# A change to a kernel

A Trainium2 kernel in raw Bass. Each change is traced through the code before it is run; then its result is given, and at the end why.

## The inputs

From the reference program:

~~~python
kernel_name = 'mk_cond_seq_d1_seqx_r4_e2ad25'
~~~

The reference program's inputs, by name, type and shape:

~~~text
x: float32 [2, 1024, 256]
itok_B_34_63: int32 [2]
fside_Bx16xSxS_0: float32 [2, 16, 1024, 1024]
mask_Bx1xSxS_bk0: bool [2, 1, 1024, 1024]
L0_cond_W_ada: float32 [256, 512]
L0_cond_b_ada: float32 [512]
L0_cond_Wq: float32 [256, 256]
L0_cond_bq: float32 [256]
L0_cond_Wk: float32 [256, 256]
L0_cond_bk: float32 [256]
L0_cond_Wv: float32 [256, 256]
L0_cond_bv: float32 [256]
L0_cond_Wo: float32 [256, 256]
L0_cond_bo: float32 [256]
L0_cond_W1: float32 [256, 1024]
L0_cond_b1: float32 [1024]
L0_cond_W2: float32 [1024, 256]
L0_cond_b2: float32 [256]
L0_cond_g2: float32 [256]
L0_cond_beta2: float32 [256]
~~~

## The kernel

This version passes the check below. Parts that the changes do not touch are left out, as marked.

~~~python
import math
from contextlib import ExitStack
import numpy as np
import concourse.bass as bass
from concourse import mybir
P = 128
B, S, D, H, F = 2, 1024, 256, 16, 1024
HD = D // H
U = B * H
T = S // P
DC = D // P
FC = F // P
HALF = T // 2
GT = 4
GN = GT * P
NG = S // GN
QK = 2 * DC
LOTS = ((0, 0, GT), (0, GT, T), (1, 0, T))
LEAD = 2
VW = 32
QUADS = 4
QW = S // QUADS
PARTS = 3
Q_STACK = ((0, 0, 3), (3, 0, 3), (6, 0, 2))
K_STACK = ((0, 0, 2), (2, 0, 2), (4, 0, 3), (7, 2, 3))
STACK_LOADS = 16 * (len(Q_STACK) + len(K_STACK))
RESIDUES = 4
QK_BANKS = (2, 3, 6)
MASK_LOTS = ((1, 1, 2, 1), (1, 1, 1, 0), (1, 1, 2, 1), (1, 1, 0, 1))
STAGED = 4
EPS = 1e-5
MASKED = -3.0e38
NO_KEY = 1.5e38
PE_MASKED = (6,)
POOL_MASKED = [t for t in range(T) if t not in PE_MASKED]
ACT_TILES = (2, 5)
PT_BANKS = (4, 5, 7)
ACT_SAVES = [(t, half) for t in range(T) for half in range(2 if t in ACT_TILES else 1)]
DVE_SAVES = [(t, 1) for t in range(T) if t not in ACT_TILES]
MAGIC = 1.5 * 2.0**23
# ... lines 41 to 43 left out
PI_BELOW = 3.1415925
# ... lines 45 to 49 left out
ALU = mybir.AluOpType
ACT = mybir.ActivationFunctionType
def layer_kernel(nc, a, out):
    q_parts = nc.dram_tensor("q_parts", (B, PARTS, HD, H, S), BF16, kind="Internal").ap()
    k_parts = nc.dram_tensor("k_parts", (B, PARTS, HD, H, S), BF16, kind="Internal").ap()
    x1_dram = nc.dram_tensor("x1_dram", (B, S, D), F32, kind="Internal").ap()
    ctx = ExitStack()
    with ctx:
        def sb(name, shape, dt=F32):
            return ctx.enter_context(nc.sbuf_tensor(name, shape, dt))
        def sem(name):
            return ctx.enter_context(nc.semaphore(name))
        def as_row(name, n):
            return a[name].rearrange("(o n) -> o n", o=1).broadcast_to([P, n])
        def as_columns(name):
            return a[name].rearrange("(c p) -> p c", p=P)
        def as_chunks(name):
            return a[name].rearrange("(c p) n -> p c n", p=P)
        early = ctx.enter_context(ExitStack())
        def early_sb(name, shape, dt=F32):
            return early.enter_context(nc.sbuf_tensor(name, shape, dt))
        ident, ident_bf = sb("ident", [P, P]), sb("ident_bf", [P, P], BF16)
        v_all = sb("v_all", [P, U, T, HD])
        ctx_all = sb("ctx_all", [P, B, T, D])
        q_st = sb("q_st", [P, 2, S], BF16)
        k_st = sb("k_st", [P, 2, S], BF16)
        v_st = sb("v_st", [P, 2, T, VW])
        raw_ctx = sb("raw_ctx", [P, QW])
        neg_max = sb("neg_max", [P, 2, T])
        inv_sum = sb("inv_sum", [P, QW // P, QUADS])
        cols = sb("cols", [P, 2 * FC + 2 * DC])
        t_i, t_bf = sb("t_i", [P, B], I32), sb("t_bf", [P, B], BF16)
        w_o = early_sb("w_o", [P, DC, D])
        w_1 = early_sb("w_1", [P, DC, F])
        w_2 = early_sb("w_2", [P, FC, D])
        neg_mask = early_sb("neg_mask", [P, B, T, S], BF16)
        ring = early_sb("ring", [P, T, S])
        big = early_sb("big", [P, 2, T, S])
        b_o_row = early_sb("b_o_row", [P, D])
        odd_parts = early_sb("odd_parts", [P, QK, PARTS, GN], BF16)
        banks = ctx.enter_context(nc.psum_tensor("banks", [P, 8, 512], F32))
        big_words = big[:, :, :, :].rearrange("p a t s -> p (a t s)")
        taken = [0]
        def carve(*shape, dt=F32):
            n = int(np.prod(shape)) // {U8: 4, BF16: 2}.get(dt, 1)
            flat = big_words[:, taken[0]:taken[0] + n]
            taken[0] += n
            assert taken[0] <= 2 * T * S
            if dt != F32:
                flat = flat.bitcast(dt)
            if len(shape) == 1:
                return flat
            names = "abc"[:len(shape)]
            sizes = dict(zip(names[1:], shape[1:]))
            return flat.rearrange(f"p ({' '.join(names)}) -> p {' '.join(names)}", **sizes)
        def over(row, n):
            return row.rearrange("p (o k) -> p o k", o=1).broadcast_to([P, n, row.shape[-1]])
        x1 = ctx_all
        mask_u8 = [carve(T, S, dt=U8) for _ in range(B)]
        w_q, w_k, w_v = (carve(DC, D) for _ in range(3))
        w_ada = carve(DC, 2 * D)
        w_q_by_dim, w_k_by_dim = (w_ada[:, c, :].rearrange("p (k n) -> p k n", k=DC) for c in range(DC))
        mod = carve(B, 2 * D)
        silu_wide = carve(DC * B, P)
        assert taken[0] == T * S
        qk_parts = [carve(QK, PARTS, GN, dt=BF16), odd_parts]
        xT = [carve(DC, GN) for _ in range(NG)]
        residue = [carve(GN) for _ in range(RESIDUES)]
        idle_tile = odd_parts[:, 0, 0, :]
        b_v = carve(D)
        b_ada = carve(2 * D)
        small = carve(32)
        freqs, b_q, b_k, b_qs = small[:, 0:1], small[:, 1:3], small[:, 3:5], small[:, 5:7]
        t_f, t_q, t_hi, t_lo = small[:, 8:10], small[:, 10:12], small[:, 12:14], small[:, 14:16]
        angle, turns, silu, e_neg = small[:, 16:20], small[:, 20:24], small[:, 24:28], small[:, 28:32]
        stats = carve(B, T, 6)
        mean_var = carve(B, T, 2)
        rstd = carve(B, T)
        consts_in, w_in, ffn_w_in = sem("consts_in"), sem("w_in"), sem("ffn_w_in")
        x_in_ready = [sem(f"x_in_ready{b}") for b in range(B)]
        x1_b_o_ready, x1_saved = sem("x1_b_o_ready"), sem("x1_saved")
        early_in, w_ada_in, b_ada_in = sem("early_in"), sem("w_ada_in"), sem("b_ada_in")
        idle_set = sem("idle_set")
        mask_in, mask_done = [sem(f"mask_in{b}") for b in range(B)], sem("mask_done")
        angle_ready, sin_ready, en_ready = sem("angle_ready"), sem("sin_ready"), sem("en_ready")
        silu_ready, ada_ready = sem("silu_ready"), sem("ada_ready")
        var_ready, std_ready, x1_ready = sem("var_ready"), sem("std_ready"), sem("x1_ready")
        xT_ready, xT_saved = sem("xT_ready"), sem("xT_saved")
        qk_ready, by_dim_ready = sem("qk_ready"), sem("by_dim_ready")
        part1_ready, residue_ready, part2_ready = sem("part1_ready"), sem("residue_ready"), sem("part2_ready")
        part3_ready = [sem(f"part3_ready_{engine}") for engine in ("dve", "pool")]
        parts_saved = [[sem(f"parts_saved{s}_{n}") for n in range(QK)] for s in range(2)]
        v_ready, v_saved, b_qs_ready = sem("v_ready"), sem("v_saved"), sem("b_qs_ready")
        dve_step, pool_step, fixed_ready = sem("dve_step"), sem("pool_step"), sem("fixed_ready")
        bias_in = [sem(f"bias_in{t}") for t in range(T)]
        shifted = sem("shifted")
# ... lines 146 to 150 left out
        def load_bias(sp, u, t):
            sp.dma_start(ring[:, t, :], a["bias"][u, t * P:(t + 1) * P, :]).then_inc(bias_in[t], 16)
        def load_stacks(sp, u, parity):
            for src, dst, stack in ((q_parts, q_st, Q_STACK), (k_parts, k_st, K_STACK)):
                for slot, first, end in stack:
                    rows = slice(slot * HD, (slot + end - first) * HD)
                    sp.dma_start(dst[rows, parity, :],
                                 src[bass.ds(u // H, 1), first:end, :, bass.ds(u % H, 1), :]
                                 .rearrange("b a d h s -> (b a d) (h s)"))\
                      .then_inc(stacks_in[parity], 16)
        def stored_parts(groups):
            return 16 * groups
        def by_dim_columns(name):
            return a[name].rearrange("(h c d) -> d h c", c=DC, d=HD // DC)
        def wait_third(engine, m):
            by_pool = m // QK == B * NG - 1
            engine.wait_ge(part3_ready[by_pool], (m % QK if by_pool else m) + 1)
        def b_qk(n):
            return (b_qs, b_k)[n // DC][:, n % DC:n % DC + 1]
        early_loads = [(t_i[:, :], as_row("itok", B)), (freqs, a["freqs"].rearrange("(p o) -> p o", o=1))]
        const_loads = [
            (ident[:, :], a["ident"]), (b_q, by_dim_columns("bq")),
            (b_k, by_dim_columns("bk")), (b_v, as_row("bv", D)), (b_o_row[:, :], as_row("bo", D)),
        ]
        b_1, b_1s = cols[:, 0:FC], cols[:, FC:2 * FC]
        g_2, beta_2 = cols[:, 2 * FC:2 * FC + DC], cols[:, 2 * FC + DC:]
        ffn_loads = [
            (w_o[:, :, :], as_chunks("Wo")), (w_1[:, :, :], as_chunks("W1")), (w_2[:, :, :], as_chunks("W2")),
            (b_1, as_columns("b1")),
            (g_2, as_columns("g2")), (beta_2, as_columns("beta2")),
        ]
        def project_v(pe, k):
            for i in range(2):
                pe.wait_ge(v_saved, 2 * k + i + 1)
                for j in range(2):
                    t = 2 * i + j
                    for kc in range(DC):
                        last = nc.tensor.matmul(banks[:, 4 + i, j * D:(j + 1) * D],
                                                xT[k % 2][:, kc, t * P:(t + 1) * P], w_v[:, kc, :],
                                                start=(kc == 0), stop=(kc == DC - 1))
                last.then_inc(v_ready, 1)
        def save_v(dve, k):
            b, g = divmod(k, NG)
            for i in range(2):
                dve.wait_ge(v_ready, 2 * k + i + 1)
                kt = g * GT + 2 * i
                nc.vector.tensor_tensor(
                    v_all[:, b * H:(b + 1) * H, kt:kt + 2, :].rearrange("p h t d -> p t h d"),
                    banks[:, 4 + i, :].rearrange("p (t h d) -> p t h d", t=2, h=H),
                    over(b_v, 2).rearrange("p t (h d) -> p t h d", h=H),
                    ALU.add).then_inc(v_saved, 1)
        def wait_apart(engine, *waits):
            targets = [(semaphore, engine.to_reg(value)) for semaphore, value in waits]
            engine.wait_ge(consts_in, 16 * len(const_loads))
            for semaphore, register in targets:
                engine.wait_ge(semaphore, register)
        def scores(pe, u, parity, t, b):
# ... lines 208 to 211 left out
            if t in PE_MASKED:
                for c in range(S // 512):
                    nc.tensor.matmul(banks[:, s + c, :], ident_bf[:, :],
                                     neg_mask[:, b, t, c * 512:(c + 1) * 512], start=True, stop=False)
            for c in range(S // 512):
                last = nc.tensor.matmul(banks[:, s + c, :], q_st[:, parity, t * P:(t + 1) * P],
                                        k_st[:, parity, c * 512:(c + 1) * 512],
                                        start=t not in PE_MASKED, stop=True)
            last.then_inc(scores_ready, 1)
        def shift(dve, u, parity, t):
            s = 2 * (t % 2)
            if t in PE_MASKED:
                in_ring = (bias_in[t], 16 * u + 16)
            else:
                in_ring = (masked, len(POOL_MASKED) * u + POOL_MASKED.index(t) + 1)
            wait_apart(dve, (scores_ready, T * u + t + 1), in_ring)
            nc.vector.tensor_tensor_reduce(
                out=ring[:, t, :], in0=banks[:, s:s + 2, :].rearrange("p b n -> p (b n)"),
                in1=ring[:, t, :], scale=-1.0, scalar=NO_KEY, op0=ALU.add, op1=ALU.min,
                accum_out=neg_max[:, parity, t:t + 1]).then_inc(shifted, 1)
        def exponentials(act, u, parity, t):
            act.wait_ge(shifted, LEAD + T * u + t + 1)
            act.activation(ring[:, t, :], ring[:, t, :], ACT.Exp, scale=-1.0,
                           bias=neg_max[:, parity, t:t + 1]).then_inc(probs_ready, 1)
        block = ctx.enter_context(nc.Block())
        @block.sync
        def _(sp):
            for dst, src in early_loads:
                sp.dma_start(dst, src, allow_slow_non_contiguous=True).then_inc(early_in, 16)
            def load_x(b):
                sp.dma_start(x1[:, b, :, :], a["x"][b, :, :].rearrange("(t p) d -> p t d", p=P))\
                  .then_inc(x_in_ready[b], 16)
            def load_mask(b):
                sp.dma_start(mask_u8[b], a["mask"][b, :, :].rearrange("(t p) k -> p t k", p=P))\
                  .then_inc(mask_in[b], 16)
            load_x(0)
            sp.dma_start(w_ada, as_chunks("W_ada")).then_inc(w_ada_in, 16)
            sp.dma_start(b_ada, as_row("b_ada", 2 * D), allow_slow_non_contiguous=True).then_inc(b_ada_in, 16)
            for w, name in ((w_q, "Wq"), (w_k, "Wk"), (w_v, "Wv")):
                sp.dma_start(w, as_chunks(name)).then_inc(w_in, 16)
            for dst, src in const_loads:
                sp.dma_start(dst, src, allow_slow_non_contiguous=True).then_inc(consts_in, 16)
            load_x(1)
            load_mask(0)
            load_mask(1)
            def store_x1(k):
                b, g = divmod(k, NG)
                sp.wait_ge(x1_b_o_ready, k + 1)
                sp.dma_start(x1_dram[b, g * GN:(g + 1) * GN, :].rearrange("(c p) d -> p c d", p=P),
                             x1[:, b, g * GT:(g + 1) * GT, :]).then_inc(x1_saved, 16)
            for k in range(B * NG):
                b, g = divmod(k, NG)
                if k == NG:
                    for s in range(2):
                        for n in range(QK):
                            sp.wait_ge(parts_saved[s][n], stored_parts(NG // 2))
                    load_stacks(sp, 0, 0)
                if k == NG + 1:
                    load_stacks(sp, 1, 1)
                    store_x1(k)
                for n in range(QK):
                    if k == B * NG - 1:
                        sp.wait_ge(pt_ready[1], T + n + 1)
                        load_bias(sp, 1, n)
                    wait_third(sp, QK * k + n)
                    dst = (q_parts, k_parts)[n // DC]
                    dims = slice(n % DC * (HD // DC), (n % DC + 1) * (HD // DC))
                    sp.dma_start(dst[b, :, dims, :, g * GN:(g + 1) * GN].rearrange("a d h s -> (d h) a s"),
                                 qk_parts[k % 2][:, n, :, :]).then_inc(parts_saved[k % 2][n], 16)
                    if n == 1 and k < B * NG - 1:
                        store_x1(k)
        @block.gpsimd
        def _(pool):
            pool.memset(idle_tile, 0.0).then_inc(idle_set, 1)
            pool.memset(v_st[:, :, :, :], 0.0).then_inc(pool_step, 1)
            pool.wait_ge(pool_step, 1)
            pool.memset(v_st[:, :, :, HD:HD + 1], 1.0)
            pool.wait_ge(consts_in, 16 * len(const_loads))
            pool.tensor_copy(ident_bf[:, :], ident[:, :]).then_inc(fixed_ready, 1)
            pool.wait_ge(x1_ready, NG)
            for dst, src in ffn_loads:
                pool.dma_start(dst, src, allow_slow_non_contiguous=True).then_inc(ffn_w_in, 16)
        @block.scalar
        def _(act):
            act.wait_ge(angle_ready, 1)
            act.activation(silu, angle, ACT.Sin).then_inc(sin_ready, 1)
            act.wait_ge(sin_ready, 1)
            act.activation(e_neg, silu, ACT.Exp, scale=-1.0).then_inc(en_ready, 1)
            def deviation(lot):
                b, first, end = LOTS[lot]
                act.wait_ge(var_ready, lot + 1)
                act.activation(rstd[:, b, first:end], mean_var[:, b, first:end, 1], ACT.Sqrt)\
                   .then_inc(std_ready, 1)
            deviation(0)
            act.wait_ge(w_in, 16 * 3)
            act.wait_ge(ada_ready, B)
            act.activation(w_q_by_dim.rearrange("p k (d h) -> p k d h", h=H),
                           w_q.rearrange("p k (h d) -> p k d h", h=H), ACT.Copy, scale=HD ** -0.5)\
              .then_inc(by_dim_ready, 1)
            act.activation(w_k_by_dim.rearrange("p k (d h) -> p k d h", h=H),
                           w_k.rearrange("p k (h d) -> p k d h", h=H), ACT.Copy).then_inc(by_dim_ready, 1)
            def copy_xT(k):
                act.wait_ge(xT_ready, k + 1)
                for c in range(DC):
                    act.activation(xT[k % 2][:, c, :], banks[:, c, :], ACT.Copy).then_inc(xT_saved, 1)
            def convert_masks(k, lot):
                first = sum(map(sum, MASK_LOTS[:k])) + sum(MASK_LOTS[k][:lot])
                for i in range(first, first + MASK_LOTS[k][lot]):
                    if i % T == 0:
                        act.wait_ge(mask_in[i // T], 16)
                    act.activation(neg_mask[:, i // T, i % T, :], mask_u8[i // T][:, i % T, :], ACT.Copy,
                                   scale=MASKED).then_inc(mask_done, 1)
            def second_part(k, n):
                m = QK * k + n
                act.wait_ge(residue_ready, len(QK_BANKS) + m + 1)
                act.activation(qk_parts[k % 2][:, n, 1, :], residue[m % RESIDUES], ACT.Copy)\
                   .then_inc(part2_ready, 1)
            assert sum(map(sum, MASK_LOTS)) == T * B
            deviation(1)
            copy_xT(0)
            act.wait_ge(b_qs_ready, 1)
            for k in range(B * NG):
                b, g = divmod(k, NG)
                for n in range(QK):
                    act.wait_ge(qk_ready, QK * k + n + 1)
                    if k >= 2:
                        act.wait_ge(parts_saved[k % 2][n], stored_parts(k // 2))
                    act.activation(qk_parts[k % 2][:, n, 0, :], banks[:, QK_BANKS[(QK * k + n) % len(QK_BANKS)], :], ACT.Identity,
                                   bias=b_qk(n)).then_inc(part1_ready, 1)
                    if n > 0:
                        second_part(k, n - 1)
                    if k == B * NG - 1 and n == 2:
                        exponentials(act, 0, 0, 0)
                    if 0 < n < QK - 1:
                        convert_masks(k, n - 1)
                if k + 1 < B * NG:
                    copy_xT(k + 1)
                convert_masks(k, 2)
                second_part(k, QK - 1)
                if k == 0:
                    deviation(2)
# ... lines 353 to 359 left out
        def _(dve):
            steps = [0]
            def step(instruction):
                instruction.then_inc(dve_step, 1)
                steps[0] += 1
                dve.wait_ge(dve_step, steps[0])
# ... lines 366 to 368 left out
            dve.wait_ge(early_in, 16 * len(early_loads))
            step(nc.vector.tensor_copy(t_f, t_i[:, :]))
            step(nc.vector.tensor_scalar(t_q, t_f, 0.01, None, ALU.mult))
            step(nc.vector.tensor_copy(t_bf[:, :], t_q))
            step(nc.vector.tensor_tensor(t_lo, t_q, t_bf[:, :], ALU.subtract))
            step(nc.vector.scalar_tensor_tensor(t_hi, t_bf[:, :], -100.0, t_f, ALU.mult, ALU.add))
            step(nc.vector.scalar_tensor_tensor(t_hi, t_lo, -100.0, t_hi, ALU.mult, ALU.add))
            step(nc.vector.scalar_tensor_tensor(t_q, t_hi, 0.01, t_q, ALU.mult, ALU.add))
            for c in range(DC):
                step(nc.vector.tensor_scalar(angle[:, c * B:(c + 1) * B], t_q, 4000.0, freqs,
                                             ALU.mult, ALU.mult))
            step(nc.vector.tensor_scalar(turns, angle, 1 / (2 * math.pi), None, ALU.mult))
            step(nc.vector.tensor_scalar(turns[:, B:], turns[:, B:], 0.25, None, ALU.add))
            step(nc.vector.tensor_scalar(turns, turns, MAGIC, None, ALU.add))
            step(nc.vector.tensor_scalar(turns, turns, -MAGIC, None, ALU.add))
            for part in (TWO_PI_1, TWO_PI_2, TWO_PI_3):
                step(nc.vector.scalar_tensor_tensor(angle, turns, -part, angle, ALU.mult, ALU.add))
            step(nc.vector.tensor_scalar(angle[:, B:], angle[:, B:], math.pi / 2, None, ALU.add))
            nc.vector.tensor_scalar(angle, angle, PI_BELOW, -PI_BELOW, ALU.min, ALU.max)\
              .then_inc(angle_ready, 1)
            def moments(b, tiles):
                dve.wait_ge(x_in_ready[b], 16)
                for t in tiles:
                    last = nc.vector.bn_stats(stats[:, b, t, :], x1[:, b, t, :])
                return last
            def variance(lot):
                b, first, end = LOTS[lot]
                for t in range(first, end):
                    last = nc.vector.bn_aggr(mean_var[:, b, t, :], stats[:, b, t, :])
                step(last)
                nc.vector.tensor_scalar(mean_var[:, b, first:end, 1], mean_var[:, b, first:end, 1], EPS, None,
                                        ALU.add).then_inc(var_ready, 1)
            step(moments(0, range(GT)))
            dve.wait_ge(en_ready, 1)
            step(nc.vector.tensor_scalar(e_neg, e_neg, 1.0, None, ALU.add))
            step(nc.vector.reciprocal(e_neg, e_neg))
            step(nc.vector.tensor_tensor(silu, silu, e_neg, ALU.mult))
            nc.vector.tensor_copy(silu_wide, silu.rearrange("p (c o) -> p c o", o=1)
                                  .broadcast_to([P, DC * B, P])).then_inc(silu_ready, 1)
            variance(0)
            step(moments(0, range(GT, T)))
            def modulation(b):
                dve.wait_ge(ada_ready, b + 1)
                dve.wait_ge(b_ada_in, 16)
                step(nc.vector.tensor_tensor(mod[:, b, :], banks[:, 6 + b, :], b_ada, ALU.add))
                step(nc.vector.tensor_scalar(mod[:, b, 0:D], mod[:, b, 0:D], 1.0, None, ALU.add))
            def invert_deviation(lot):
                b, first, end = LOTS[lot]
                dve.wait_ge(std_ready, lot + 1)
                step(nc.vector.reciprocal(rstd[:, b, first:end], rstd[:, b, first:end]))
            def scale_x1(k):
                b, g = divmod(k, NG)
                for t in range(g * GT, (g + 1) * GT):
                    last = nc.vector.scalar_tensor_tensor(
                        x1[:, b, t, :], x1[:, b, t, :], mean_var[:, b, t, 0:1], mod[:, b, 0:D],
                        ALU.subtract, ALU.mult)
                step(last)
            def shift_x1(k):
                b, g = divmod(k, NG)
                for t in range(g * GT, (g + 1) * GT):
                    last = nc.vector.scalar_tensor_tensor(
                        x1[:, b, t, :], x1[:, b, t, :], rstd[:, b, t:t + 1], mod[:, b, D:2 * D],
                        ALU.mult, ALU.add)
                last.then_inc(x1_ready, 1)
            def third_part(k, n):
                m = QK * k + n
                dve.wait_ge(part2_ready, m + 1)
                nc.vector.tensor_tensor(qk_parts[k % 2][:, n, 2, :], residue[m % RESIDUES],
                                        qk_parts[k % 2][:, n, 1, :], ALU.subtract).then_inc(part3_ready[0], 1)
            invert_deviation(0)
            modulation(0)
            scale_x1(0)
            shift_x1(0)
            variance(1)
            dve.wait_ge(consts_in, 16 * len(const_loads))
            nc.vector.tensor_scalar(b_qs, b_q, HD ** -0.5, None, ALU.mult).then_inc(b_qs_ready, 1)
            for k in range(B * NG):
                b, g = divmod(k, NG)
                if k == 0:
                    invert_deviation(1)
                    scale_x1(1)
                    shift_x1(1)
                elif k < B * NG - 1:
                    scale_x1(k + 1)
                for n in range(QK):
                    m = QK * k + n
                    dve.wait_ge(part1_ready, m + 1)
                    if m >= RESIDUES:
                        wait_third(dve, m - RESIDUES)
                    nc.vector.scalar_tensor_tensor(residue[m % RESIDUES], banks[:, QK_BANKS[m % len(QK_BANKS)], :], b_qk(n),
                                                   qk_parts[k % 2][:, n, 0, :], ALU.add, ALU.subtract)\
                      .then_inc(residue_ready, 1)
                    if k < B * NG - 1 and n > 0:
                        third_part(k, n - 1)
                    if k == 0 and n < 2:
                        step(moments(1, range(n * GT, n * GT + GT)))
                    if k == 0 and n == 2:
                        variance(2)
# ... lines 467 to 471 left out
                if k < B * NG - 1:
                    third_part(k, QK - 1)
                if k == 0:
                    modulation(1)
                    invert_deviation(2)
        @block.tensor
        def _(pe):
            pe.sem_inc(xT_saved, DC)
            def idle_matmuls(count):
                for _ in range(count):
                    nc.tensor.matmul(banks[:, 5, :], idle_tile[:, 0:P], idle_tile, start=True, stop=True)
            pe.wait_ge(idle_set, 1)
            pe.wait_ge(early_in, 16 * len(early_loads))
            idle_matmuls(18)
            pe.wait_ge(silu_ready, 1)
            pe.wait_ge(w_ada_in, 16)
            for i in range(B):
                for c in range(DC):
                    last = nc.tensor.matmul(banks[:, 6 + i, :], silu_wide[:, c * B + i, :], w_ada[:, c, :],
                                            start=(c == 0), stop=(c == DC - 1))
                last.then_inc(ada_ready, 1)
            idle_matmuls(8)
            pe.wait_ge(consts_in, 16 * len(const_loads))
            def transpose_x1(k):
                b, g = divmod(k, NG)
                pe.wait_ge(x1_ready, k + 1)
                pe.wait_ge(xT_saved, DC * k + DC)
                for c in range(DC):
                    for i in range(GT):
                        last = nc.tensor.transpose(banks[:, c, i * P:(i + 1) * P],
                                                   x1[:, b, g * GT + i, c * P:(c + 1) * P], ident[:, :])
                last.then_inc(xT_ready, 1)
            transpose_x1(0)
            idle_matmuls(4)
            pe.wait_ge(w_in, 16 * 3)
            for k in range(B * NG):
                for n in range(QK):
                    w, c = (w_q_by_dim, w_k_by_dim)[n // DC], n % DC
                    if k == 0 and n % DC == 0:
                        pe.wait_ge(by_dim_ready, n // DC + 1)
                    pe.wait_ge(residue_ready, QK * k + n + 1)
                    for kc in range(DC):
                        if n == 0:
                            pe.wait_ge(xT_saved, DC + DC * k + kc + 1)
                        last = nc.tensor.matmul(banks[:, QK_BANKS[(QK * k + n) % len(QK_BANKS)], :], w[:, kc, c * P:(c + 1) * P],
                                                xT[k % 2][:, kc, :], start=(kc == 0), stop=(kc == DC - 1))
                    last.then_inc(qk_ready, 1)
                    if k == B * NG - 1 and n == 1:
# ... lines 520 to 532 left out
        def pt_bank(half, t):
            return PT_BANKS[(2 * t + half) % 3]
        def wait_half_saved(pe, u, t, half):
            saves, saved = (ACT_SAVES, act_saved) if (t, half) in ACT_SAVES else (DVE_SAVES, dve_saved)
            pe.wait_ge(saved, len(saves) * (u + 1) + saves.index((t, half)) + 1)
        def wait_bank_free(pe, u, t, half):
            if 2 * t + half >= 3:
                wait_half_saved(pe, u, *divmod(2 * t + half - 3, 2))
            else:
                last = max(g for g in range(2 * T) if g % 3 == 2 * t + half)
                wait_half_saved(pe, u - 1, *divmod(last, 2))
        def save_raw(act, u):
            act.wait_ge(pv_done, u + 3)
            act.wait_ge(back_ready, u + 1)
            act.activation(raw_ctx[:, :], banks[:, 6, 0:QW], ACT.Copy).then_inc(raw_saved, 1)
        def back(pe, u):
            pe.wait_ge(raw_saved, u + 2)
            pe.wait_ge(ctx_stored, u + 1)
            for i in range(QW // P):
                last = nc.tensor.transpose(banks[:, 6, i * P:(i + 1) * P],
                                           raw_ctx[:, i * P:(i + 1) * P], ident[:, :])
            last.then_inc(back_ready, 1)
        def invert_sums(dve, u):
            dve.wait_ge(back_ready, u + 2)
            nc.vector.reciprocal(inv_sum[:, :, :], out_back[:, :, :, HD]).then_inc(inv_ready, 1)
        def normalise(dve, u):
            dve.wait_ge(inv_ready, u + 1)
            dst = ctx_all[:, bass.ds(u // H, 1), :, bass.ds((u % H) * HD, HD)]\
                .rearrange("p o (j i) d -> p (o i) j d", i=QW // P)
            nc.vector.tensor_tensor(
                dst, out_back[:, :, :, 0:HD],
                inv_sum[:, :, :].rearrange("p i (j o) -> p i j o", o=1)
                .broadcast_to([P, QW // P, QUADS, HD]),
                ALU.mult).then_inc(ctx_stored, 1)
        def transpose_ctx(pe, k):
            b, g = divmod(k, NG)
            for c in range(DC):
                for i in range(GT):
                    last = nc.tensor.transpose(banks[:, DC * g + c, i * P:(i + 1) * P],
                                               ctx_all[:, b, g * GT + i, c * P:(c + 1) * P], ident[:, :])
            last.then_inc(ctxT_ready, 1)
        def head_pairs(engine, first, end, emit):
            assert first % 2 == 0 and end % 2 == 0
            with engine.Fori(0, (end - first) // 2) as i:
                for parity in range(2):
                    emit(2 * i + first + parity, parity)
        @block.sync
        def _(sp):
            def head(u, parity, ahead=True, first=0):
                for t in range(first, T):
                    sp.wait_ge(pt_ready[1], T + T * u - T + t + 1)
                    load_bias(sp, u, t)
                    if t == 5 and ahead:
                        sp.wait_ge(scores_ready, T * u)
                        load_stacks(sp, u + 1, 1 - parity)
            head(1, 1, first=QK)
            for s in range(2):
                for n in range(QK):
                    sp.wait_ge(parts_saved[s][n], stored_parts(NG * B // 2))
            head_pairs(sp, 2, U - 2, head)
            head(U - 2, 0)
            head(U - 1, 1, ahead=False)
        @block.gpsimd
        def _(pool):
            def mask(u, t):
                pool.wait_ge(bias_in[t], 16 * u + 16)
                pool.tensor_tensor(
                    ring[:, t, :], ring[:, t, :],
                    neg_mask[:, bass.ds(u // H, 1), t, :].rearrange("p o k -> p (o k)"),
                    ALU.add).then_inc(masked, 1)
            def head(u, parity):
                for t in POOL_MASKED:
                    mask(u, t)
            for i in range(B * NG):
                b, g = divmod(i, NG)
                pool.wait_ge(xT_ready, i + 1)
                rows = x1[:, b, g * GT:(g + 1) * GT, :]
                pool.tensor_tensor(rows, rows, over(b_o_row[:, :], GT), ALU.add).then_inc(x1_b_o_ready, 1)
            k = B * NG - 1
            for i, t in enumerate(POOL_MASKED):
                pool.wait_ge(mask_done, t + 1)
                mask(0, t)
                n = i - (len(POOL_MASKED) - 1 - QK)
                if 0 <= n < QK:
                    pool.wait_ge(part2_ready, QK * k + n + 1)
                    pool.tensor_tensor(qk_parts[k % 2][:, n, 2, :], residue[(QK * k + n) % RESIDUES],
                                       qk_parts[k % 2][:, n, 1, :], ALU.subtract).then_inc(part3_ready[1], 1)
            head(1, 1)
            head_pairs(pool, 2, H, head)
            pool.wait_ge(mask_done, T * B)
            head_pairs(pool, H, U, head)
        @block.vector
        def _(dve):
            def head(u, parity, normalises=True, ahead=True):
                for t in range(T):
                    if t == 0:
                        dve.wait_ge(pv_done, u + 1)
                    if t + LEAD < T:
                        shift(dve, u, parity, t + LEAD)
                    elif ahead:
                        shift(dve, u + 1, 1 - parity, t + LEAD - T)
                    if t == 0 and normalises:
                        invert_sums(dve, u - 2)
                    if t not in ACT_TILES:
                        dve.wait_ge(pt_ready[1], T + T * u + t + 1)
                        nc.vector.tensor_copy(pts[parity][:, HALF:T, t * P:(t + 1) * P],
                                              banks[:, pt_bank(1, t), :].rearrange("p (k q) -> p k q", k=HALF))\
                          .then_inc(dve_saved, 1)
                    if t == 0 and normalises:
                        normalise(dve, u - 2)
# ... lines 643 to 646 left out
            head(1, 1, normalises=False)
            dve.wait_ge(x1_saved, 16 * NG * B)
            head_pairs(dve, 2, U - 2, head)
            head(U - 2, 0)
# ... lines 651 to 654 left out
        def _(act):
            def head(u, parity, saves=True, ahead=True):
                for t in range(T):
                    if t + 1 < T:
                        exponentials(act, u, parity, t + 1)
                    elif ahead:
                        exponentials(act, u + 1, 1 - parity, 0)
                    if t == 0:
                        act.wait_ge(pv_done, u + 1)
                        if saves:
                            save_raw(act, u - 2)
                    if t == 4:
                        act.activation(
                            v_st[:, parity, :, 0:HD],
                            v_all[:, bass.ds(u, 1), :, :].rearrange("p o t d -> p (o t) d"),
                            ACT.Copy).then_inc(v_staged, 1)
                    for half in range(2 if t in ACT_TILES else 1):
                        act.wait_ge(pt_ready[half], T * half + T * u + t + 1)
                        act.activation(pts[parity][:, half * HALF:(half + 1) * HALF, t * P:(t + 1) * P],
                                       banks[:, pt_bank(half, t), :].rearrange("p (k q) -> p k q", k=HALF),
                                       ACT.Copy).then_inc(act_saved, 1)
# ... lines 676 to 684 left out
        def _(pe):
            def transposes(u, t):
                pe.wait_ge(probs_ready, T * u + t + 1)
                for half in range(2):
                    wait_bank_free(pe, u, t, half)
                    for k in range(HALF):
                        kt = half * HALF + k
                        last = nc.tensor.transpose(banks[:, pt_bank(half, t), k * P:(k + 1) * P],
                                                   ring[:, t, kt * P:(kt + 1) * P], ident[:, :])
                    last.then_inc(pt_ready[half], 1)
            def values(u, parity, kt):
# ... lines 696 to 705 left out
                if kt == T - 1:
                    last.then_inc(pv_done, 1)
            def head(u, parity, b, ahead=True, before=2):
                for t in range(T):
                    if t + LEAD < T:
                        scores(pe, u, parity, t + LEAD, b)
                    elif ahead:
                        scores(pe, u + 1, 1 - parity, t + LEAD - T, b)
                    transposes(u, t)
                    if t == 0 and before >= 2:
                        back(pe, u - 2)
                    if before >= 1 and t % 2:
                        values(u - 1, 1 - parity, t - 1)
                        values(u - 1, 1 - parity, t)
            pe.sem_inc(pt_ready[1], T)
            pe.sem_inc(pv_done, 2)
            pe.sem_inc(back_ready, 1)
            pe.wait_ge(residue_ready, len(QK_BANKS) + QK * NG * B)
            scores(pe, 0, 0, 1, 0)
            pe.wait_ge(v_saved, 2 + 2 * NG * B)
# ... lines 726 to 777 left out
        GROUPS = B * NG
        UP_BANKS = 4
        EXACT = ((0, 0), (0, 1), (1, 0))
        def proj_bank(k, i):
            return (4, 5, 7, 6, 7, 6, 4, 5)[2 * k + i]
        def xn_bank(k, c):
            return (4, 4, 0, 2)[k] + c
        def of_batch(tensor, b, first, n):
            return tensor[:, bass.ds(b, 1), first:first + n, :].rearrange("p o t d -> p (o t) d")
        @block.sync
        def _(sp):
            sp.wait_ge(x1_saved, 16 * NG * B)
            for b in range(B):
                sp.wait_ge(v_staged, H * (b + 1))
# ... lines 792 to 794 left out
            sp.wait_ge(masked, len(POOL_MASKED) * U)
            sp.dma_start(b_2, as_row("b2", D)).then_inc(rows_in, 16)
            with sp.Fori(0, B) as b:
                for g in range(NG):
# ... lines 799 to 805 left out
        def _(pool):
            def add_b_2(k):
                x2_g = x2[:, k // NG, (k % NG) * GT:(k % NG + 1) * GT, :]
                pool.wait_ge(xn_ready, k + 1)
                pool.tensor_tensor(x2_g, x2_g, over(b_2, GT), ALU.add).then_inc(x2_biased, 1)
            def split_gated(b):
                for g in range(NG):
                    for f in range(FC):
                        pool.wait_ge(gated_hi_ready, FC * NG * b + FC * g + f + 1)
                        pool.tensor_tensor(gated_lo[g][:, f, :], unsplit[:, f % STAGED, :],
                                           gated_hi[g][:, f, :].bitcast(F32), ALU.subtract)\
                            .then_inc(gated_split, 1)
# ... lines 818 to 836 left out
            def copy_ctxT(k):
                act.wait_ge(ctxT_ready, k + 1)
                for c in range(DC):
                    i = DC * (k % NG) + c
                    act.activation(ctxT_hi[:, i, :], banks[:, i, :], ACT.Copy).then_inc(ctxT_hi_ready, 1)
            def deviation_x2(k):
                act.wait_ge(var3_ready, k + 1)
                act.activation(rstd3[:, GT * k:GT * (k + 1)], mean_var3[:, GT * k:GT * (k + 1), 1],
                               ACT.Sqrt).then_inc(std3_ready, 1)
            def normalise_x2(k):
                b = k // NG
                act.wait_ge(shift3_ready, k + 1)
                for t in range(GT * k, GT * (k + 1)):
                    last = act.activation(xn[:, b, t - b * T, :], x2[:, b, t - b * T, :], ACT.Identity,
                                          scale=rstd3[:, t:t + 1], bias=shift3[:, t:t + 1])
                last.then_inc(xn_ready, 1)
            def copy_hT(k):
                act.wait_ge(hT_ready, k + 1)
                for c in range(DC):
                    i = DC * (k % NG) + c
                    if k > 0:
                        act.wait_ge(hT_split, DC * (k - 1) + c + 1)
                    for dst in (unsplit[:, 2 + c, :], hT_hi[k // NG][:, i, :]):
                        last = act.activation(dst, banks[:, xn_bank(k, c), :], ACT.Identity,
                                              scale=g_2[:, c:c + 1], bias=beta_2[:, c:c + 1])
                    last.then_inc(hT_saved, 1)
            def split_weight(hi, w):
                act.activation(hi[:, :, :], w[:, :, :], ACT.Copy).then_inc(w_hi_ready, 1)
            def sigmoid(b, n):
                done = FC * NG * b + n
                act.wait_ge(up_ready, done + 1)
                act.wait_ge(gated_ready, UP_BANKS + done - 2 + 1)
                act.activation(sig[:, n % 2, :], banks[:, n % UP_BANKS, :], ACT.Sigmoid, scale=1.702,
                               bias=b_1s[:, n % FC:n % FC + 1]).then_inc(sig_ready, 1)
            def high_part(b, n):
                g, f = divmod(n, FC)
                act.wait_ge(gated_ready, UP_BANKS + FC * NG * b + n + 1)
                act.activation(gated_hi[g][:, f, :], unsplit[:, f % STAGED, :], ACT.Copy)\
                   .then_inc(gated_hi_ready, 1)
            def activate(b, first=0):
                for n in range(first, NG * FC + 1):
                    if n < NG * FC:
                        sigmoid(b, n)
                    if n > 0:
                        high_part(b, n - 1)
# ... lines 882 to 912 left out
        def _(dve):
            steps = [0]
            def step(instruction):
                instruction.then_inc(dve_step3, 1)
                steps[0] += 1
                dve.wait_ge(dve_step3, steps[0])
            def split_ctxT(k):
                for c in range(DC):
                    i = DC * (k % NG) + c
                    dve.wait_ge(ctxT_hi_ready, DC * k + c + 1)
                    nc.vector.tensor_tensor(ctxT_lo[:, i, :], banks[:, i, :], ctxT_hi[:, i, :].bitcast(F32),
                                            ALU.subtract).then_inc(ctxT_lo_ready, 1)
            def add_proj(k, i):
                b, g = divmod(k, NG)
# ... lines 927 to 929 left out
                nc.vector.tensor_tensor(
                    pair, banks[:, proj_bank(k, i), :].rearrange("p (c d) -> p c d", c=2), pair,
                    ALU.add).then_inc(x2_ready, 1)
                dve.wait_ge(x2_ready, 4 + 2 * k + i + 1)
                for c in range(2):
# ... lines 935 to 937 left out
            def variance_x2(k):
                for t in range(GT * k, GT * (k + 1)):
                    last = nc.vector.bn_aggr(mean_var3[:, t, :], stats3[:, t, :])
                step(last)
                variance = mean_var3[:, GT * k:GT * (k + 1), 1]
                nc.vector.tensor_scalar(variance, variance, EPS, None, ALU.add).then_inc(var3_ready, 1)
            def shift_x2(k):
                dve.wait_ge(std3_ready, k + 1)
                root = rstd3[:, GT * k:GT * (k + 1)]
                step(nc.vector.reciprocal(root, root))
                nc.vector.scalar_tensor_tensor(shift3[:, GT * k:GT * (k + 1)],
                                               mean_var3[:, GT * k:GT * (k + 1), 0], -1.0, root,
                                               ALU.mult, ALU.mult).then_inc(shift3_ready, 1)
            dve.sem_inc(gated_ready, UP_BANKS)
            dve.sem_inc(x2_ready, 4)
# ... lines 953 to 956 left out
            def split_hT(k):
                for c in range(DC):
                    i = DC * (k % NG) + c
                    dve.wait_ge(hT_saved, DC * k + c + 1)
                    nc.vector.tensor_tensor(hT_lo[k // NG][:, i, :], unsplit[:, 2 + c, :],
                                            hT_hi[k // NG][:, i, :].bitcast(F32), ALU.subtract)\
                      .then_inc(hT_split, 1)
            def gate(b, g, late_sums, first=0, end=FC):
                for f in range(first, end):
                    n = FC * NG * b + FC * g + f
                    dve.wait_ge(gated_split, n + 1)
                    dve.wait_ge(sig_ready, 2 + n + 1)
                    nc.vector.scalar_tensor_tensor(unsplit[:, f % STAGED, :], banks[:, f % UP_BANKS, :],
                                                   b_1[:, f:f + 1], sig[:, f % 2, :],
                                                   ALU.add, ALU.mult).then_inc(gated_ready, 1)
                    if f in late_sums:
                        add_proj(NG + g, late_sums.index(f))
            def add_down(b, g):
                dve.wait_ge(x2_biased, NG * b + g + 1)
                for i in range(2):
                    dve.wait_ge(down_ready, 2 * NG * b + 2 * g + i + 1)
                    pair = x2[:, b, g * GT + 2 * i:g * GT + 2 * i + 2, :]
                    nc.vector.tensor_tensor(
                        pair, banks[:, UP_BANKS + i, :].rearrange("p (c d) -> p c d", c=2), pair,
                        ALU.add).then_inc(y_ready, 1)
            nc.vector.tensor_scalar(b_1s, b_1, 1.702, None, ALU.mult).then_inc(b_1s_ready, 1)
            split_ctxT(0)
            split_ctxT(1)
# ... lines 985 to 1032 left out
            def transpose_xn(k):
                b, g = divmod(k, NG)
                pe.wait_ge(xn_ready, k + 1)
                for c in range(DC):
                    for i in range(GT):
                        last = nc.tensor.transpose(banks[:, xn_bank(k, c), i * P:(i + 1) * P],
                                                   xn[:, b, g * GT + i, c * P:(c + 1) * P], ident[:, :])
                last.then_inc(hT_ready, 1)
# ... lines 1041 to 1099 left out
_INS = {
# ... lines 1101 to 1106 left out
def kernel(**inputs):
# ... lines 1108 to 1116 left out
    aps = {n: nc.dram_tensor(f"in_{n}", v.shape, mybir.dt.from_np(v.dtype), kind="ExternalInput").ap()
           for n, v in arrays.items()}
    out = nc.dram_tensor("out_x", (B, S, D), F32, kind="ExternalOutput").ap()
# ... lines 1120 to 1123 left out
~~~

## The check

Each version is built for the chip and then run in the instruction-level simulator with its race detector on. The run must end, and the outputs must be finite and agree with the reference within bounds. A version can fail by a data race, a semaphore race, a deadlock, NaN or inf, wrong values, a read of memory that it has not written, or a refusal by the build. The simulator fills memory that was never written with NaN and refuses most reads of bytes that still belong to an earlier tile.

## Change 1, to the kernel above

~~~diff
--- before.py
+++ after.py
@@ -86,6 +86,7 @@
         ring = early_sb("ring", [P, T, S])
         big = early_sb("big", [P, 2, T, S])
         b_o_row = early_sb("b_o_row", [P, D])
+        w_by_dim = early_sb("w_by_dim", [P, 2, DC, D])
         odd_parts = early_sb("odd_parts", [P, QK, PARTS, GN], BF16)
         banks = ctx.enter_context(nc.psum_tensor("banks", [P, 8, 512], F32))
         big_words = big[:, :, :, :].rearrange("p a t s -> p (a t s)")
@@ -108,7 +109,7 @@
         mask_u8 = [carve(T, S, dt=U8) for _ in range(B)]
         w_q, w_k, w_v = (carve(DC, D) for _ in range(3))
         w_ada = carve(DC, 2 * D)
-        w_q_by_dim, w_k_by_dim = (w_ada[:, c, :].rearrange("p (k n) -> p k n", k=DC) for c in range(DC))
+        w_q_by_dim, w_k_by_dim = (w_by_dim[:, i, :, :] for i in range(2))
         mod = carve(B, 2 * D)
         silu_wide = carve(DC * B, P)
         assert taken[0] == T * S
@@ -116,8 +117,10 @@
         xT = [carve(DC, GN) for _ in range(NG)]
         residue = [carve(GN) for _ in range(RESIDUES)]
         idle_tile = odd_parts[:, 0, 0, :]
+        b_o_wide = residue[RESIDUES - 1][:, 0:DC * P].rearrange("p (c m) -> p c m", c=DC)
         b_v = carve(D)
         b_ada = carve(2 * D)
+        b_o_cols = carve(DC)
         small = carve(32)
         freqs, b_q, b_k, b_qs = small[:, 0:1], small[:, 1:3], small[:, 3:5], small[:, 5:7]
         t_f, t_q, t_hi, t_lo = small[:, 8:10], small[:, 10:12], small[:, 12:14], small[:, 14:16]
@@ -127,9 +130,11 @@
         rstd = carve(B, T)
         consts_in, w_in, ffn_w_in = sem("consts_in"), sem("w_in"), sem("ffn_w_in")
         x_in_ready = [sem(f"x_in_ready{b}") for b in range(B)]
-        x1_b_o_ready, x1_saved = sem("x1_b_o_ready"), sem("x1_saved")
+        x1_saved = sem("x1_saved")
         early_in, w_ada_in, b_ada_in = sem("early_in"), sem("w_ada_in"), sem("b_ada_in")
         idle_set = sem("idle_set")
+        b_o_in, b_ada_ready, b_o_wide_ready = sem("b_o_in"), sem("b_ada_ready"), sem("b_o_wide_ready")
+        b_o_qk_ready, b_o_v_ready = sem("b_o_qk_ready"), sem("b_o_v_ready")
         mask_in, mask_done = [sem(f"mask_in{b}") for b in range(B)], sem("mask_done")
         angle_ready, sin_ready, en_ready = sem("angle_ready"), sem("sin_ready"), sem("en_ready")
         silu_ready, ada_ready = sem("silu_ready"), sem("ada_ready")
@@ -170,7 +175,7 @@
         early_loads = [(t_i[:, :], as_row("itok", B)), (freqs, a["freqs"].rearrange("(p o) -> p o", o=1))]
         const_loads = [
             (ident[:, :], a["ident"]), (b_q, by_dim_columns("bq")),
-            (b_k, by_dim_columns("bk")), (b_v, as_row("bv", D)), (b_o_row[:, :], as_row("bo", D)),
+            (b_k, by_dim_columns("bk")), (b_v, as_row("bv", D)), (b_o_cols, as_columns("bo")),
         ]
         b_1, b_1s = cols[:, 0:FC], cols[:, FC:2 * FC]
         g_2, beta_2 = cols[:, 2 * FC:2 * FC + DC], cols[:, 2 * FC + DC:]
@@ -247,6 +252,7 @@
             load_x(0)
             sp.dma_start(w_ada, as_chunks("W_ada")).then_inc(w_ada_in, 16)
             sp.dma_start(b_ada, as_row("b_ada", 2 * D), allow_slow_non_contiguous=True).then_inc(b_ada_in, 16)
+            sp.dma_start(b_o_row[:, :], as_row("bo", D), allow_slow_non_contiguous=True).then_inc(b_o_in, 16)
             for w, name in ((w_q, "Wq"), (w_k, "Wk"), (w_v, "Wv")):
                 sp.dma_start(w, as_chunks(name)).then_inc(w_in, 16)
             for dst, src in const_loads:
@@ -256,7 +262,7 @@
             load_mask(1)
             def store_x1(k):
                 b, g = divmod(k, NG)
-                sp.wait_ge(x1_b_o_ready, k + 1)
+                sp.wait_ge(x1_ready, k + 1)
                 sp.dma_start(x1_dram[b, g * GN:(g + 1) * GN, :].rearrange("(c p) d -> p c d", p=P),
                              x1[:, b, g * GT:(g + 1) * GT, :]).then_inc(x1_saved, 16)
             for k in range(B * NG):
@@ -286,7 +292,13 @@
             pool.memset(v_st[:, :, :, :], 0.0).then_inc(pool_step, 1)
             pool.wait_ge(pool_step, 1)
             pool.memset(v_st[:, :, :, HD:HD + 1], 1.0)
+            pool.wait_ge(b_ada_in, 16)
+            pool.wait_ge(b_o_in, 16)
+            pool.tensor_tensor(b_ada[:, D:2 * D], b_ada[:, D:2 * D], b_o_row[:, :], ALU.add)\
+                .then_inc(b_ada_ready, 1)
             pool.wait_ge(consts_in, 16 * len(const_loads))
+            pool.tensor_copy(b_o_wide, b_o_cols.rearrange("p (c o) -> p c o", o=1).broadcast_to([P, DC, P]))\
+                .then_inc(b_o_wide_ready, 1)
             pool.tensor_copy(ident_bf[:, :], ident[:, :]).then_inc(fixed_ready, 1)
             pool.wait_ge(x1_ready, NG)
             for dst, src in ffn_loads:
@@ -304,7 +316,6 @@
                    .then_inc(std_ready, 1)
             deviation(0)
             act.wait_ge(w_in, 16 * 3)
-            act.wait_ge(ada_ready, B)
             act.activation(w_q_by_dim.rearrange("p k (d h) -> p k d h", h=H),
                            w_q.rearrange("p k (h d) -> p k d h", h=H), ACT.Copy, scale=HD ** -0.5)\
               .then_inc(by_dim_ready, 1)
@@ -409,7 +420,7 @@
             step(moments(0, range(GT, T)))
             def modulation(b):
                 dve.wait_ge(ada_ready, b + 1)
-                dve.wait_ge(b_ada_in, 16)
+                dve.wait_ge(b_ada_ready, 1)
                 step(nc.vector.tensor_tensor(mod[:, b, :], banks[:, 6 + b, :], b_ada, ALU.add))
                 step(nc.vector.tensor_scalar(mod[:, b, 0:D], mod[:, b, 0:D], 1.0, None, ALU.add))
             def invert_deviation(lot):
@@ -441,13 +452,18 @@
             shift_x1(0)
             variance(1)
             dve.wait_ge(consts_in, 16 * len(const_loads))
-            nc.vector.tensor_scalar(b_qs, b_q, HD ** -0.5, None, ALU.mult).then_inc(b_qs_ready, 1)
+            dve.wait_ge(b_o_qk_ready, 1)
+            nc.vector.tensor_tensor(b_k, b_k, banks[:, 4, D + DC:D + 2 * DC], ALU.subtract)
+            nc.vector.scalar_tensor_tensor(b_qs, b_q, HD ** -0.5, banks[:, 4, D:D + DC], ALU.mult, ALU.subtract)\
+              .then_inc(b_qs_ready, 1)
             for k in range(B * NG):
                 b, g = divmod(k, NG)
                 if k == 0:
                     invert_deviation(1)
                     scale_x1(1)
                     shift_x1(1)
+                    dve.wait_ge(b_o_v_ready, 1)
+                    step(nc.vector.tensor_tensor(b_v, b_v, banks[:, 4, 0:D], ALU.subtract))
                 elif k < B * NG - 1:
                     scale_x1(k + 1)
                 for n in range(QK):
@@ -490,8 +506,14 @@
                     last = nc.tensor.matmul(banks[:, 6 + i, :], silu_wide[:, c * B + i, :], w_ada[:, c, :],
                                             start=(c == 0), stop=(c == DC - 1))
                 last.then_inc(ada_ready, 1)
-            idle_matmuls(8)
             pe.wait_ge(consts_in, 16 * len(const_loads))
+            pe.wait_ge(by_dim_ready, 2)
+            for n in range(QK):
+                w, c = (w_q_by_dim, w_k_by_dim)[n // DC], n % DC
+                for kc in range(DC):
+                    last = nc.tensor.matmul(banks[:, 4, D + n:D + n + 1], w[:, kc, c * P:(c + 1) * P],
+                                            b_o_cols[:, kc:kc + 1], start=(kc == 0), stop=(kc == DC - 1))
+            last.then_inc(b_o_qk_ready, 1)
             def transpose_x1(k):
                 b, g = divmod(k, NG)
                 pe.wait_ge(x1_ready, k + 1)
@@ -502,8 +524,12 @@
                                                    x1[:, b, g * GT + i, c * P:(c + 1) * P], ident[:, :])
                 last.then_inc(xT_ready, 1)
             transpose_x1(0)
-            idle_matmuls(4)
             pe.wait_ge(w_in, 16 * 3)
+            pe.wait_ge(b_o_wide_ready, 1)
+            for kc in range(DC):
+                last = nc.tensor.matmul(banks[:, 4, 0:D], b_o_wide[:, kc, :], w_v[:, kc, :],
+                                        start=(kc == 0), stop=(kc == DC - 1))
+            last.then_inc(b_o_v_ready, 1)
             for k in range(B * NG):
                 for n in range(QK):
                     w, c = (w_q_by_dim, w_k_by_dim)[n // DC], n % DC
@@ -603,11 +629,7 @@
             def head(u, parity):
                 for t in POOL_MASKED:
                     mask(u, t)
-            for i in range(B * NG):
-                b, g = divmod(i, NG)
-                pool.wait_ge(xT_ready, i + 1)
-                rows = x1[:, b, g * GT:(g + 1) * GT, :]
-                pool.tensor_tensor(rows, rows, over(b_o_row[:, :], GT), ALU.add).then_inc(x1_b_o_ready, 1)
+            pool.wait_ge(x1_ready, B * NG)
             k = B * NG - 1
             for i, t in enumerate(POOL_MASKED):
                 pool.wait_ge(mask_done, t + 1)
~~~

### Trace

1. The diff, in order.
 - SBUF: new `w_by_dim` [P,2,2,256] fp32. `w_q_by_dim` and `w_k_by_dim` move there from `w_ada`.
 - Carves: `b_o_wide` aliases `residue[3][:, 0:256]`; new `b_o_cols` has 2 words.
 - Semaphores: `x1_b_o_ready` goes; `b_o_in`, `b_ada_ready`, `b_o_wide_ready`, `b_o_qk_ready`, `b_o_v_ready` arrive.
 - Loads: `bo` arrives as columns in `const_loads` and as a row under `b_o_in`. `store_x1` waits on `x1_ready`.
 - Pool: adds `b_o_row` into `b_ada[:, D:2*D]` and fills `b_o_wide`. Its four x1 additions become one wait.
 - ACT: the `ada_ready` wait goes.
 - DVE: `b_k`, `b_qs`, `b_v` subtract bank 4 columns 258:260, 256:258, 0:256.
 - PE: 12 idle matmuls go; 8 one-column matmuls and 2 of 256 columns go into bank 4.

2. Space, in bytes per partition.
 - Lasting: ident 512, ident_bf 256, v_all 16384, ctx_all 16384, q_st 4096, k_st 4096, v_st 2048, raw_ctx 1024, neg_max 64, inv_sum 32, cols 80, t_i 8, t_bf 4; together 44988.
 - Early: 2048 + 8192 + 8192 + 32768 + 32768 + 65536 + 1024 + 4096 + 12288 = 166912.
 - The total is 211900 against about 212800. The roughly 900 bytes left cover rounding of the small tensors.
 - First carve half: 4096 + 1536 + 1024 + 1024 + 512 = 8192, so the assert holds. Second half: 3072 + 2048 + 2048 + 256 + 512 + 2 + 32 + 96 + 32 + 16 = 8114, within 8192.

3. Does dropping `act.wait_ge(ada_ready, B)` expose `w_ada`? The by-dim copies now write `w_by_dim`, which no other shown line writes, and `w_ada` keeps only its DMA writer. Their source has `w_in` at 48. No hazard remains.

4. `b_ada`: Pool waits `b_ada_in` 16 and `b_o_in` 16, adds, then increments `b_ada_ready`. `modulation` waits for that, so both the DMA half and the Pool half have landed. The shift half of `mod` then carries bo, and x1 becomes the old x1 plus bo. The scale half is untouched.

5. Values. With x1 + bo projected, q gains scaled Wq^T·bo, k gains Wk^T·bo and v gains bo·Wv.
 - `b_o_cols[p, kc]` is bo[128·kc + p], which matches the rows of `w[:, kc, ...]`.
 - n = 0,1 fill columns 256,257 from the already scaled `w_q_by_dim`; `b_qs` = `b_q`·scale − those. n = 2,3 fill 258,259, and `b_k` subtracts them.
 - `b_o_wide` repeats bo over 128 output partitions, so columns 0:256 hold bo·Wv on every partition.
 - x1_dram holds x1 + bo as before. The arithmetic agrees.

6. Operands: each DVE correction has one PSUM input and one SBUF input, fp32. Pool touches SBUF only. Each group opens with `start=True` and closes before the next starts in bank 4. A later `start` clears bits, not data, so columns 256:260 survive the V group.

7. `b_o_wide` against `residue[3]`: its first residue write is m=3, after `part1_ready` 4, which needs `qk_ready` 4, from a matmul behind both V-correction matmuls. TensorE completes matmuls in program order. Pool's write precedes through `b_o_wide_ready`. Closed.

8. The `b_k` subtraction has no increment; the following `b_qs` instruction has one. The Trainium skill describes the VectorE queue as strict FIFO with a pipeline drain, and warns that this alone does not protect a same-engine read after write. `b_qs` does not read `b_k`. DVE's own reads of `b_k` at n=2 come after several `step` waits; ACT's come after `b_qs_ready`.

9. Could the new waits form a cycle?
 - PE waits `by_dim_ready` 2; ACT needs only `var_ready` 1 and `w_in`, and DVE's `variance(0)` precedes any wait on PE.
 - DVE then waits `ada_ready`, issued earlier on PE, and `b_ada_ready`, fed by SP loads and Pool.
 - `x1_ready` 1 releases `transpose_x1(0)`. `b_o_v_ready` then needs `w_in` and `b_o_wide_ready`, neither needing a later DVE instruction. No cycle.

10. Removed Pool block: its `xT_ready` waits 1..4 went with it. They protected x1 rows from Pool's write while PE transposed them; that write no longer exists. `store_x1(k)` waits `x1_ready` k+1: 1, then 2, up to 4, each after the last shift of its group. DVE still waits `x1_saved` 64 before normalising into the same tensor.

11. Bank 4 between DVE's b_v correction and `project_v(0)`: m=3 on PE waits `residue_ready` 4, with 3 initial increments. The fourth comes from DVE after `step(nc.vector.tensor_tensor(b_v, ...))`. A projection after n=3 is therefore ordered. The call itself is in left-out lines, so no fault is drawn from it.

12. Bank 4 between DVE's q/k corrections and PE's V correction.
 - DVE order: `shift_x1(0)` increments `x1_ready` to 1; then `variance(1)`; waits on `consts_in` and `b_o_qk_ready`; then reads of `banks[:, 4, D + DC:D + 2 * DC]` and `banks[:, 4, D:D + DC]`.
 - PE order: `b_o_qk_ready`; `transpose_x1(0)` waits `x1_ready` 1 and `xT_saved` 2, the latter from PE's own opening increment; then `w_in` 48, `b_o_wide_ready` 1; then writes to `banks[:, 4, 0:D]`.
 - Is there an edge from DVE's reads to PE's V matmuls? `x1_ready` 1 is raised before those reads. `w_in` comes from DMA and `b_o_wide_ready` from Pool. `b_qs_ready`, raised after them, is awaited only by ACT, and PE does not await its consequences before the V matmuls.
 - No edge runs the other way, since `b_o_v_ready` is awaited later on DVE.
 - The bytes differ, columns 256:260 against 0:256, but both lie in bank 4 on all 128 partitions. The Trainium skill states that a TensorE write and a VectorE read in one bank and quadrant collide even on disjoint columns, and that guarding must go by bank rather than address.

13. Timing may hide it: eight fp32 transposes stand before PE's V matmuls, while DVE has four `bn_aggr`, two small operations and the reads. A late DVE stream can still meet them, and nothing forbids it.

14. Weighing. Space, values, deadlock and the `residue[3]` alias close. The one unclosed place is step 12, where two engines share PSUM bank 4 with no order between them. A detector that judges order by bank reports it on every schedule; one that looks only at bytes, or at actual simulated overlap, would let it through. The forecast is a PSUM bank conflict between the V-correction matmul and the `b_k`/`b_qs` reads, with considerable doubt.

Verdict before the run: it fails with a data race (chance of passing: 45 in 100).

### Result

The version failed with a data race.

~~~text
PsumBankConflict: PSUM bank conflict (core 0): DVE READ(banks) and the earlier PE WRITE(banks) both use PSUM bank 4, partitions 0-31, and nothing orders them: the earlier instruction is PE instruction #40 and engine DVE is only synchronized with PE instructions through #30.
Prior Instruction I-590 :  PE Matmult out=[dt.float32@banks_set+2048:[[4096, 128], [1, 256]]] in=[dt.float32@big_set+5376:[[16384, 128], [1, 256]], dt.float32@big_set+14976:[[16384, 128], [1, 128]]] start_tensor_calc=False stop_tensor_calc=True tile_size=(128, 128) tile_position=(0, 0)  update:S[b_o_v_ready]++1
Current Instruction I-380 : DVE TensorTensor wait:S[b_o_qk_ready]>=1 out=[dt.float32@big_set+16133:[[16384, 128], [1, 2]]] in=[dt.float32@big_set+16133:[[16384, 128], [1, 2]], dt.float32@banks_set+2306:[[4096, 128], [1, 2]]] op=AluOpType.subtract 
~~~

## Trying a fix

Step 12 found it: PE #40 is the V correction's closing matmul, eight transposes and two matmuls past #30, the last one-column matmul. I-380, the `b_k` subtraction, knows only #30. A PE wait on `b_qs_ready` supplies the missing edge and covers both DVE reads.

~~~diff
--- before.py
+++ after.py
@@ -527,4 +527,5 @@
             pe.wait_ge(w_in, 16 * 3)
             pe.wait_ge(b_o_wide_ready, 1)
+            pe.wait_ge(b_qs_ready, 1)
             for kc in range(DC):
                 last = nc.tensor.matmul(banks[:, 4, 0:D], b_o_wide[:, kc, :], w_v[:, kc, :],
~~~

`b_qs_ready` rises with the second DVE read of bank 4, behind the `b_k` read in the same queue, so the V matmuls follow both. No cycle arises: DVE needs only `b_o_qk_ready`, already raised by PE, and loads before it. `x1_ready` 1 comes earlier on DVE. ACT's wait on the same count is unaffected, and no space is added. The remaining risk is a second fault in left-out lines, such as the calls of `project_v`. Chance of passing: 88 in 100.

The patched version passed the check.

The run confirms that with the wait on `b_qs_ready` PE's V matmuls follow both DVE reads, and that the check then passes; the patched version was not run on a chip. The patch cures the fault and gives up only the overlap of the V group, and of the PE work queued behind it, with those reads and the DVE work before them. The forecast's "DVE needs only `b_o_qk_ready`" is too narrow: after `shift_x1(0)`, `variance(1)` also waits on DVE's own `dve_step`.

## Why change 1 failed

The deciding rule, in the message and in the Trainium skill, is that two engines sharing a PSUM bank and quadrant need ordering, whatever the bytes. Before the change these corrections did not exist: the printed uses of bank 4 at this stage were `project_v` and `save_v`, kept in turn by `v_saved` and `v_ready`.

On a chip (not run), real overlap would raise `PSUM_COLLISION` and mostly return wrong data. The printed order permits that overlap without making it certain.

The trace in hindsight. The forecast was right. Step 12 decided it, tracing the PE waits between `b_o_qk_ready` and the V group and finding none raised after DVE's reads. The result settles the doubt in step 14: this checker judges by bank and quadrant, so disjoint columns did not help. The patched version passed with that one order added.

One step has a false count. Step 13 says "four `bn_aggr`, two small operations and the reads"; after `x1_ready`, `variance(1)` issues four `bn_aggr` and one `tensor_scalar` before the reads. Step 9's "ACT needs only `var_ready` 1 and `w_in`" leaves out ACT's earlier waits on `angle_ready` and on its own `sin_ready`; neither needs PE, so its conclusion stands.

The space totals recount to 211900 and 8114. Step 11 rested partly on unprinted lines, for the first `project_v` call and the three opening `residue_ready` increments.

To carry over. When a change brings accesses by two engines into one PSUM bank, list the pairs of their reads and writes that share a 32-partition quadrant of it, and find for each pair the wait that orders one before the other, even where the columns are disjoint.
